# A change to a kernel

A Trainium2 kernel in raw Bass. Each change is traced through the code before it is run; then its result is given, and at the end why.

## The inputs

From the reference program:

~~~python
kernel_name = 'mk_decoder_preln_d2_seqx_r8_95ce6c'
~~~

The reference program's inputs, by name, type and shape:

~~~text
x: float32 [64, 128, 128]
ctx_512: float32 [64, 77, 64]
L0_attn_Wqkv: float32 [128, 384]
L0_attn_bqkv: float32 [384]
L0_attn_Wout: float32 [128, 128]
L0_attn_bout: float32 [128]
L0_attn_omega: float32 [2, 16, 8, 32]
L0_attn_quad_nodes: float32 [2]
L0_attn_quad_weights: float32 [2]
L0_xattn_Wq: float32 [128, 1024]
L0_xattn_Wk: float32 [64, 1024]
L0_xattn_Wv: float32 [64, 1024]
L0_xattn_Wo: float32 [1024, 128]
L0_xattn_bo: float32 [128]
L0_ffn_wqkv: float32 [2, 128, 1536]
L0_ffn_q_scale: float32 [2, 64]
L0_ffn_k_scale: float32 [2, 64]
L0_ffn_wo: float32 [2, 512, 128]
L0_ffn_ln_g: float32 [2, 128]
L0_ffn_ln_b: float32 [2, 128]
L0_ffn_w1: float32 [2, 128, 682]
L0_ffn_b1: float32 [2, 682]
L0_ffn_w2: float32 [2, 341, 128]
L0_ffn_b2: float32 [2, 128]
L1_attn_norm_weight: float32 [128]
L1_attn_fwd_W_in: float32 [772, 128]
L1_attn_fwd_conv_w: float32 [512, 4]
L1_attn_fwd_conv_b: float32 [512]
L1_attn_fwd_dt_bias: float32 [4]
L1_attn_fwd_A_log: float32 [4]
L1_attn_fwd_D: float32 [4]
L1_attn_fwd_norm_w: float32 [256]
L1_attn_fwd_W_out: float32 [128, 256]
L1_attn_bwd_W_in: float32 [772, 128]
L1_attn_bwd_conv_w: float32 [512, 4]
L1_attn_bwd_conv_b: float32 [512]
L1_attn_bwd_dt_bias: float32 [4]
L1_attn_bwd_A_log: float32 [4]
L1_attn_bwd_D: float32 [4]
L1_attn_bwd_norm_w: float32 [256]
L1_attn_bwd_W_out: float32 [128, 256]
L1_attn_proj_W: float32 [128, 256]
L1_attn_proj_b: float32 [128]
L1_xattn_Wq: float32 [128, 128]
L1_xattn_bq: float32 [128]
L1_xattn_Wk: float32 [64, 128]
L1_xattn_bk: float32 [128]
L1_xattn_Wv: float32 [64, 128]
L1_xattn_bv: float32 [128]
L1_xattn_Wo: float32 [128, 128]
L1_xattn_bo: float32 [128]
L1_ffn_W1: float32 [16, 128, 64]
L1_ffn_b1: float32 [16, 64]
L1_ffn_W2: float32 [16, 64, 128]
L1_ffn_b2: float32 [16, 128]
L1_ffn_Wr: float32 [128, 16]
L1_ffn_br: float32 [16]
~~~

## The kernel

This version passes the check below. Parts that the changes do not touch are left out, as marked.

~~~python
from contextlib import ExitStack
import numpy as np
import concourse.bass as bass
from concourse import mybir
F32 = mybir.dt.float32
ALU = mybir.AluOpType
ACT = mybir.ActivationFunctionType
AX = mybir.AxisListType.X
T = 128
C = 128
LN_EPS = 1e-5
class Steps:
# ... lines 13 to 15 left out
        self.orders = [[(name, lane) for group in groups for lane in ls for name in group.split()] for ls in lanes]
# ... lines 17 to 20 left out
        for sem in self.sems:
            eng.sem_inc(sem, self.per_trip)
    def did(self, name, lane):
        n = lane % len(self.sems)
        order = self.orders[n]
        assert order[self.next[n]] == (name, lane), (order[self.next[n]], name, lane)
        self.next[n] = (self.next[n] + 1) % self.per_trip
        return self.sems[n], 1
    def at(self, name, trip, lane, ago=0):
        n = lane % len(self.sems)
        place = self.orders[n].index((name, lane)) + 1
        return self.sems[n], trip * self.per_trip + (self.per_trip * (1 - ago) + place)
class Batch:
    def __init__(self, base, trip=None, turn=2):
        self.base, self.trip, self.turn, self.lane, self.slot = base, trip, turn, base % 2, base % 4
# ... lines 36 to 44 left out
class Stage:
    def __init__(self, sem, names):
        self.sem, self.names, self.next = sem, names.split(), 0
    def start(self, eng):
        eng.sem_inc(self.sem, 2 * len(self.names))
    def did(self, name):
        assert self.names[self.next] == name, (self.names[self.next], name)
        self.next = (self.next + 1) % len(self.names)
        return self.sem, 1
    def at(self, name, b, ago=0):
        per = len(self.names)
        return self.sem, b.times(per, (2 - ago) * per + self.names.index(name) + 1)
# ... lines 57 to 78 left out
    def sem(self, name):
        self.sems.append(self.nc.alloc_semaphore(f"{self.prefix}_{name}"))
        return self.sems[-1]
# ... lines 82 to 87 left out
def diagonal(buf, blocks, step, width, rows=128):
    whole = buf[:]
    return bass.AP(tensor=whole.tensor, offset=whole.offset,
                   ap=[[whole.ap[0][0], rows], [step, blocks], [1, width]])
def constants(nc, g, block_scope):
    m = Memory(nc, block_scope, "k")
    g.ident = m.sb("ident", [128, 128])
    g.tri = m.sb("tri", [128, 128])
    g.after = m.sb("after", [128, 128])
# ... lines 97 to 101 left out
    with nc.Block() as block:
# ... lines 103 to 107 left out
        def _(pool):
            for i, (buf, value) in enumerate([(g.ident, 0.0), (g.shift, 0.0), (g.tri, 1.0), (g.after, 1.0),
# ... lines 110 to 112 left out
            pool.affine_select(out=g.ident[:], in_=g.ident[:], compare_op=ALU.not_equal, fill=1.0,
# ... lines 114 to 126 left out
def both(m, name, shape):
    return [m.sb(f"{name}{lane}", shape) for lane in (0, 1)]
def row_statistics(v, vec, trip, l, stats, mv, carrier, src):
    v.bn_stats(stats, src).then_inc(*vec.did("stats", l))
# ... lines 131 to 137 left out
def linear_attention(nc, g):
    H, HD, M, R = 16, 8, 32, 2
    GROUPS, HALVES = 4, 2
    d = g.d
    with ExitStack() as stack:
# ... lines 143 to 168 left out
        loaded, zeroed, prep = m.sem("loaded"), m.sem("zeroed"), m.sem("prep")
# ... lines 170 to 189 left out
        NLOAD, NZERO = 16 * (4 + R + 8 + H), 5
        two = lambda ap: ap.rearrange("p a c -> p (a c)")
        many = lambda ap: ap.rearrange("p i h a t -> p (i h a t)")
        with nc.Block() as block:
            @block.sync
            def _(sp):
# ... lines 196 to 201 left out
                for p in range(4):
                    r = p % 2
                    rows = slice(32 * p, 32 * p + 32)
                    sp.dma_start(node[rows, :], row_bc(d["L0_attn_quad_nodes"][r:r + 1], 32)).then_inc(loaded, 16)
                    sp.dma_start(fweight[rows, 0:1], row_bc(d["L0_attn_quad_weights"][r:r + 1], 32)).then_inc(loaded, 16)
# ... lines 207 to 210 left out
                def step(at):
                    b = at(NORM)
                    if b:
                        src = flat(g.x[:, bass.ds(b.index if b.trip is None else sp.snap(b.index), 1), :])
                        sp.wait_ge(*pool_norm.at("xb", b, ago=2))
                        sp.dma_start(xin[b.lane][:], src).then_inc(x_in[b.lane], 16)
                pipeline(sp, g.NB, LAST + 1, step)
            @block.gpsimd
            def _(gp):
# ... lines 220 to 224 left out
                gp.wait_ge(zeroed, NZERO)
# ... lines 226 to 231 left out
                gp.wait_ge(zeroed, NZERO + 2)
# ... lines 233 to 306 left out
            def _(te):
# ... lines 308 to 311 left out
                te.wait_ge(zeroed, NZERO + 2)
                def scores(b, u):
                    for i2 in (0, 1):
                        for half in range(HALVES):
                            for a in (0, 1):
                                rows = slice(64 * a, 64 * a + 64)
                                mm = te.matmul(score[:, a, 2 * i2 + half], ef[b.lane][rows, 2 * u + i2, half, 1],
                                               ef[b.lane][rows, 2 * u + i2, half, 0], start=True, stop=True)
                    mm.then_inc(*pe_score.did(f"s{u}"))
                def step(at):
                    b = at(FEAT)
                    if b:
# ... lines 324 to 326 left out
                        for a in (0, 1):
                            mm = te.transpose(turned[:, a], qkv[b.lane][:, C * a:C * a + C], g.ident[:])
                        mm.then_inc(*pe_feat.did("qkT"))
                    b = at(LAST)
                    if b:
                        te.wait_ge(*act_out.at("oT", b))
                        for i in range(GROUPS):
                            mm = te.transpose(front[:, T * i:T * i + T], oT[b.lane][:, i], g.ident[:])
# ... lines 335 to 341 left out
                    if b:
# ... lines 343 to 348 left out
                        for half in range(HALVES):
                            for i in range(GROUPS):
                                rows = slice(32 * i, 32 * i + 32)
                                mm = te.matmul(feat[:, i, 2 * T * half:2 * T * half + 2 * T],
                                               omega[rows, half].rearrange("p a r m -> p (a r m)"),
                                               two(qkT[b.lane][rows]), start=True, stop=True)
                        mm.then_inc(*pe_feat.did("f"))
                    b = at(LAST)
                    if b:
                        te.wait_ge(*vec_out.at("att", b))
                        te.transpose(turned[:, 2], att[b.lane][:], g.ident[:]).then_inc(*pe_last.did("attT"))
# ... lines 360 to 370 left out
                    if b:
# ... lines 372 to 375 left out
                        for i in range(GROUPS):
                            for j in range(4):
                                rows = slice(32 * j, 32 * j + 32)
                                mm = te.matmul(feat[rows, 0, T * i:T * i + T], vpad[b.lane][:, 4 * i + j],
# ... lines 380 to 387 left out
                    if b:
# ... lines 389 to 391 left out
                        te.transpose(feat[:, 3, 0:T], xn[b.lane][:], g.ident[:]).then_inc(*pe_norm.did("xnT"))
# ... lines 393 to 492 left out
                pipeline(v, g.NB, LAST + 1, step)
def cross_attention(nc, g):
    H, HD, CD, S = 16, 64, g.d["ctx_512"].shape[2], g.d["ctx_512"].shape[1]
    PAIRS = H // 2
    HB = 6
    d = g.d
    with ExitStack() as stack:
        m = Memory(nc, stack, "ca")
        wqk = m.sb("wqk", [C, PAIRS, 2, CD])
        wvo = m.sb("wvo", [2 * CD, PAIRS, C])
        with ExitStack() as once:
            mo = Memory(nc, once, "cw")
            wq = mo.sb("wq", [C, H * HD])
            wk = mo.sb("wk", [CD, H * HD])
            wv = mo.sb("wv", [CD, H * HD])
            wo = mo.sb("wo", [2 * HD, PAIRS, C])
            wqT = mo.sb("wqT", [2 * HD, PAIRS, C])
            wkT = mo.sb("wkT", [2 * HD, PAIRS, CD])
            wvT = mo.sb("wvT", [2 * HD, PAIRS, CD])
            pw = mo.ps("pw", [128, 4, 512])
            pp = mo.ps("pp", [128, 4, 512])
            loaded, turned, copied, product = (mo.sem(n) for n in ("loaded", "turned", "copied", "product"))
            done = mo.sem("done")
            with nc.Block() as block:
                @block.sync
                def _(sp):
                    sp.dma_start(wq[:], d["L0_xattn_Wq"]).then_inc(loaded, 16)
                    sp.dma_start(wk[:], d["L0_xattn_Wk"]).then_inc(loaded, 16)
                    sp.dma_start(wv[:], d["L0_xattn_Wv"]).then_inc(loaded, 16)
                    sp.dma_start(wo[:], d["L0_xattn_Wo"].rearrange("(j p) n -> p j n", p=128)).then_inc(loaded, 16)
                @block.tensor
                def _(te):
                    te.wait_ge(loaded, 64)
                    for j in range(PAIRS):
                        mm = te.transpose(pw[:, j // 4, C * (j % 4):C * (j % 4) + C], wq[:, 128 * j:128 * j + 128],
                                          g.ident[:])
                    mm.then_inc(turned, 1)
                    for i, w in enumerate((wk, wv)):
                        for j in range(PAIRS):
                            mm = te.transpose(pw[:, 2 + i, CD * j:CD * j + CD], w[:, 128 * j:128 * j + 128],
                                              g.ident[0:CD, 0:CD])
                        mm.then_inc(turned, 1)
                    te.wait_ge(copied, 3)
                    for h in range(H):
                        rows = slice(64 * (h % 2), 64 * (h % 2) + 64)
                        mm = te.matmul(pp[:, h % 2, CD * (h // 2):CD * (h // 2) + CD], wqT[rows, h // 2],
                                       wkT[rows, h // 2], start=True, stop=True)
                    mm.then_inc(product, 1)
                    for h in range(H):
                        rows = slice(64 * (h % 2), 64 * (h % 2) + 64)
                        j = h // 2
                        if h == PAIRS:
                            te.wait_ge(done, 1)
                        bank = 2 + h % 2 if h < PAIRS else h % 2
                        mm = te.matmul(pp[rows, bank, C * (j % 4):C * (j % 4) + C],
                                       wvT[rows, j], wo[rows, j], start=True, stop=True)
                    mm.then_inc(product, 1)
                @block.vector
                def _(v):
                    v.wait_ge(turned, 1)
                    v.tensor_copy(wqT[:].rearrange("p j c -> p (j c)"), pw[:, 0:2].rearrange("p a c -> p (a c)")
                                  ).then_inc(copied, 1)
                    for i, w in enumerate((wkT, wvT)):
                        v.wait_ge(turned, 2 + i)
                        v.tensor_copy(w[:].rearrange("p j c -> p (j c)"), pw[:, 2 + i, 0:PAIRS * CD]
                                      ).then_inc(copied, 1)
                    v.wait_ge(product, 1)
                    v.tensor_scalar(wqk[:].rearrange("p j a c -> p a j c"),
                                    pp[:, 0:2, 0:PAIRS * CD].rearrange("p a (j c) -> p a j c", c=CD),
                                    HD ** -0.5, None, ALU.mult).then_inc(done, 1)
                    v.wait_ge(product, 2)
                    for a in (0, 1):
                        rows = slice(64 * a, 64 * a + 64)
                        for half in (0, 1):
                            bank = 2 + a if half == 0 else a
                            v.tensor_copy(wvo[rows, 4 * half:4 * half + 4],
                                          pp[rows, bank, 0:4 * C].rearrange("p (j c) -> p j c", c=C)
                                          ).then_inc(done, 1)
        bo = m.sb("bo", [T, C])
        eps = m.sb("eps", [128, 1])
# ... lines 573 to 579 stand in the diff
        probT = [m.sb(f"probT{l}", [S, 2, 2, 4, T]) for l in (0, 1)]
        oT = both(m, "oT", [2 * CD, PAIRS, T])
        go_ps = m.ps("go_ps", [128, PAIRS, T])
        turn_ps = m.ps("turn_ps", [128, 2, 4, T])
        score_ps = m.ps("score_ps", [128, 3, 512])
        y_ps = m.ps("y_ps", [128, 512])
        loaded, zeroed = m.sem("loaded"), m.sem("zeroed")
        t_in, c_in = m.lanes("t_in"), m.lanes("c_in")
        vec_norm = Stage(m.sem("vec_norm"), "stats mv xn")
        vec_soft = Stage(m.sem("vec_soft"), "max0 max1 sub0 sub1")
        vec_sum = Stage(m.sem("vec_sum"), "sum rsum")
        vec_out = Stage(m.sem("vec_out"), "x")
        act_norm = Stage(m.sem("act_norm"), "lnv rstd")
        act_turn = Stage(m.sem("act_turn"), "xnT")
        act_key = Stage(m.sem("act_key"), "gT")
        act_soft = Stage(m.sem("act_soft"), "exp")
# ... lines 596 to 609 stand in the diff
        tail_ps = score_ps[:, 2, 0:(H - 2 * HB) * S].rearrange("p (h s) -> p h s", s=S)
        with nc.Block() as block:
            @block.sync
            def _(sp):
                sp.dma_start(bo[:], row_bc(d["L0_xattn_bo"])).then_inc(loaded, 16)
                sp.wait_ge(zeroed, NZERO)
                def step(at):
                    b = at(TURN)
                    if b:
# ... lines 619 to 626 stand in the diff
                        src = d["ctx_512"][bass.ds(index, 1)].rearrange("b s c -> (b s) c")
                        sp.wait_ge(*pe_out.at("o", b, ago=2))
                        sp.dma_start(ctx[b.lane][:], src).then_inc(c_in[b.lane], 16)
# ... lines 630 to 637 stand in the diff
                gp.wait_ge(loaded, 16)
                def step(at):
                    b = at(SUMS)
                    if b:
                        gp.wait_ge(*vec_sum.at("rsum", b))
                        gp.tensor_tensor(prob[b.slot][:], prob[b.slot][:],
                                         sm[b.lane][:, 1].unsqueeze(2).to_broadcast([T, H, S]), ALU.mult
                                         ).then_inc(*pool_prob.did("norm"))
                    b = at(NORM)
                    if b:
                        gp.wait_ge(*vec_norm.at("xn", b))
                        gp.tensor_tensor(one(b), one(b), bo[:], ALU.add).then_inc(*pool_norm.did("xb"))
                pipeline(gp, g.NB, OUT + 1, step, turn=4)
            @block.scalar
            def _(sc):
                sc.preload_act_table_set("natural_log_exp_and_others")
                for stage in (act_norm, act_turn, act_key, act_soft, act_prob, act_out):
                    stage.start(sc)
                sc.wait_ge(zeroed, NZERO)
                def heads(b, u):
                    sc.wait_ge(*pe_prob.at(f"pT{u}", b))
                    sc.activation(probT[b.lane][:, u].rearrange("s a j t -> s (a j t)"),
                                  turn_ps[0:S].rearrange("s a j t -> s (a j t)"), ACT.Copy
                                  ).then_inc(*act_prob.did(f"pT{u}"))
                def step(at):
                    b = at(OUT)
                    if b:
                        sc.wait_ge(*pe_out.at("o", b))
                        sc.activation(oT[b.lane][:].rearrange("p j t -> p (j t)"), go_ps[:].rearrange("p j t -> p (j t)"),
                                      ACT.Copy).then_inc(*act_out.did("oT"))
                    b = at(PROB)
                    if b:
                        sc.wait_ge(*pe_out.at("o", b, ago=2))
                        heads(b, 0)
                    b = at(TURN)
                    if b:
                        sc.wait_ge(*pe_turn.at("xnT", b))
                        sc.activation(xnT[b.lane][:], y_ps[:, C:C + T], ACT.Copy).then_inc(*act_turn.did("xnT"))
                    b = at(KEY)
                    if b:
                        sc.wait_ge(*pe_key.at("g", b))
                        sc.activation(gT[b.lane][:].rearrange("p j t -> p (j t)"), go_ps[:].rearrange("p j t -> p (j t)"),
                                      ACT.Copy).then_inc(*act_key.did("gT"))
                    b = at(PROB)
                    if b:
                        heads(b, 1)
                    b = at(SOFT)
                    if b:
                        sc.wait_ge(*vec_soft.at("sub1", b))
                        sc.activation(prob[b.slot][:], prob[b.slot][:], ACT.Exp).then_inc(*act_soft.did("exp"))
                    b = at(NORM)
                    if b:
                        l = b.lane
                        sc.wait_ge(*vec_norm.at("mv", b))
                        sc.activation(rstd[l][:, 0:1], mv[l][:, 1:2], ACT.Ln, bias=eps[:]).then_inc(*act_norm.did("lnv"))
                        sc.wait_ge(*act_norm.at("lnv", b))
                        sc.activation(rstd[l][:, 1:2], rstd[l][:, 0:1], ACT.Exp, scale=-0.5).then_inc(*act_norm.did("rstd"))
                pipeline(sc, g.NB, OUT + 1, step, turn=4)
            @block.tensor
            def _(te):
                for stage in (pe_turn, pe_key, pe_prob, pe_out):
                    stage.start(te)
                te.wait_ge(zeroed, NZERO)
# ... lines 701 to 707 stand in the diff
                    if b:
                        te.wait_ge(c_in[b.lane], b.loaded())
                        te.wait_ge(*act_prob.at("pT1", b))
                        if at(KEY + 1):
                            te.wait_ge(*act_key.at("gT", at(KEY + 1)))
                        for u in (0, 1):
                            for a in (0, 1):
                                mm = te.matmul(go_ps[CD * a:CD * a + CD, 4 * u:4 * u + 4].rearrange("p j t -> p (j t)"),
                                               ctx[b.lane][:], probT[b.lane][:, u, a].rearrange("s j t -> s (j t)"),
                                               start=True, stop=True)
                        mm.then_inc(*pe_out.did("o"))
                    b = at(PROB)
                    if b:
                        te.wait_ge(*pool_prob.at("norm", b))
                        te.wait_ge(*act_prob.at("pT1", b, ago=1))
                        heads(b, 0)
                    b = at(TURN)
                    if b:
                        te.wait_ge(*vec_norm.at("xn", b))
                        if at(OUT + 1):
                            te.wait_ge(*vec_out.at("x", at(OUT + 1)))
                        te.transpose(y_ps[:, C:C + T], xn[b.lane][:], g.ident[:]).then_inc(*pe_turn.did("xnT"))
                    b = at(KEY)
                    if b:
                        te.wait_ge(*act_turn.at("xnT", b))
                        if at(OUT):
                            te.wait_ge(*act_out.at("oT", at(OUT)))
                        for j in range(PAIRS):
                            mm = te.matmul(go_ps[:, j], wqk[:, j].rearrange("p a c -> p (a c)"), xnT[b.lane][:],
                                           start=True, stop=True)
                        mm.then_inc(*pe_key.did("g"))
                    b = at(PROB)
                    if b:
                        te.wait_ge(*act_prob.at("pT0", b))
                        heads(b, 1)
                    b = at(OUT)
                    if b:
                        te.wait_ge(*act_out.at("oT", b))
                        if at(TURN):
                            te.wait_ge(*act_turn.at("xnT", at(TURN)))
                        elif at(OUT + 1):
                            te.wait_ge(*vec_out.at("x", at(OUT + 1)))
                        for j in range(PAIRS):
                            mm = te.matmul(y_ps[:, 0:C], oT[b.lane][:, j], wvo[:, j], start=(j == 0), stop=(j == PAIRS - 1))
                        mm.then_inc(*pe_out.did("y"))
                    b = at(KEY)
                    if b:
                        te.wait_ge(t_in[b.lane], b.loaded(32))
# ... lines 756 to 764 stand in the diff
            def _(v):
                for stage in (vec_norm, vec_soft, vec_sum, vec_out):
                    stage.start(v)
                v.wait_ge(zeroed, NZERO)
                def step(at):
                    b = at(SOFT)
                    if b:
                        l = b.lane
                        two = lambda ap: ap[:, 0:2 * HB].rearrange("p (a h) -> p a h", a=2)
                        v.wait_ge(*pe_key.at("s", b))
                        v.tensor_reduce(two(mx[l]), wide_ps, AX, ALU.max).then_inc(*vec_soft.did("max0"))
                        v.tensor_reduce(mx[l][:, 2 * HB:H], tail_ps, AX, ALU.max).then_inc(*vec_soft.did("max1"))
                        v.wait_ge(*vec_soft.at("max0", b))
                        v.tensor_tensor(wide(prob[b.slot]), wide_ps,
                                        two(mx[l]).unsqueeze(3).to_broadcast([T, 2, HB, S]), ALU.subtract
                                        ).then_inc(*vec_soft.did("sub0"))
                        v.wait_ge(*vec_soft.at("max1", b))
                        v.tensor_tensor(tail(prob[b.slot]), tail_ps,
                                        mx[l][:, 2 * HB:H].unsqueeze(2).to_broadcast([T, H - 2 * HB, S]), ALU.subtract
                                        ).then_inc(*vec_soft.did("sub1"))
                    b = at(SUMS)
                    if b:
                        l = b.lane
                        v.wait_ge(*act_soft.at("exp", b))
                        v.wait_ge(*pool_prob.at("norm", b, ago=2))
                        v.tensor_reduce(sm[l][:, 0], prob[b.slot][:], AX, ALU.add).then_inc(*vec_sum.did("sum"))
                        v.wait_ge(*vec_sum.at("sum", b))
                        v.reciprocal(sm[l][:, 1], sm[l][:, 0]).then_inc(*vec_sum.did("rsum"))
                    b = at(NORM)
                    if b:
                        l = b.lane
                        v.bn_stats(stats[l][:], one(b)).then_inc(*vec_norm.did("stats"))
                        v.wait_ge(*vec_norm.at("stats", b))
                        v.memset(rstd[l][:, 1:2], 0.0)
                        v.bn_aggr(mv[l][:], stats[l][:]).then_inc(*vec_norm.did("mv"))
                    b = at(OUT)
                    if b:
                        v.wait_ge(*pe_out.at("y", b))
                        v.wait_ge(*pool_norm.at("xb", b))
                        v.tensor_tensor(one(b), one(b), y_ps[:, 0:C], ALU.add).then_inc(*vec_out.did("x"))
                    b = at(NORM)
                    if b:
                        l = b.lane
                        v.wait_ge(*act_norm.at("rstd", b))
                        v.wait_ge(*pe_turn.at("xnT", b, ago=2))
                        v.tensor_scalar(xn[l][:], one(b), mv[l][:, 0:1], rstd[l][:, 1:2], ALU.subtract, ALU.mult
                                        ).then_inc(*vec_norm.did("xn"))
                pipeline(v, g.NB, OUT + 1, step, turn=4)
QK_SCALE = 8.0
ROT_DIM = 64
def shape_tables():
    window, half = 64, np.arange(0, ROT_DIM, 2, dtype=np.float32)
    t = np.arange(T, dtype=np.float32)
    freqs = t[:, None] * (np.float32(1.0) / np.float32(10000.0) ** (half / ROT_DIM))[None, :]
    base = (half + 0.4 * ROT_DIM) / (1.4 * ROT_DIM)
    scale = base[None, :] ** ((t - T // 2) / float(window // 2))[:, None]
    rot = np.zeros((T, 2, 2, ROT_DIM), np.float32)
    for side, s in enumerate((scale * QK_SCALE, 1.0 / scale)):
        rot[:, side, 0] = np.concatenate([np.cos(freqs) * s] * 2, axis=-1)
        rot[:, side, 1] = np.concatenate([-np.sin(freqs) * s, np.sin(freqs) * s], axis=-1)
    return {"rot": rot}
def laid_out(inputs):
    return {"ctx_T": np.ascontiguousarray(np.swapaxes(np.asarray(inputs["ctx_512"]), 1, 2))}
def local_attention(nc, g, layer):
    H, HD = 8, ROT_DIM
    PAIRS, INNER, HALF = H // 2, H * HD, C // 2
    d = g.d
    first = layer == 0
    with ExitStack() as stack:
        m = Memory(nc, stack, f"l{layer}")
        wqkv = m.sb("wqkv", [C, 3, INNER])
        wo = m.sb("wo", [2 * HD, PAIRS, C])
        rot = m.sb("rot", [T, 2, 2, HD])
        qks = m.sb("qks", [T, 2, 2, HD])
        eps, lnscale = m.sb("eps", [128, 1]), m.sb("lnscale", [128, 1])
        stats, mv, rstd = both(m, "stats", [T, 6]), both(m, "mv", [T, 2]), both(m, "rstd", [T, 2])
        stats0, mv0, rstd0 = both(m, "stats0", [T, 6]), both(m, "mv0", [T, 2]), both(m, "rstd0", [T, 2])
        h, h2, hT = both(m, "h", [T, C]), both(m, "h2", [T, C]), both(m, "hT", [C, T])
        sq, rc, rs = (both(m, n, [T, 2, H, HD]) for n in ("sq", "rc", "rs"))
        ss = both(m, "ss", [T, 3, 2 * H])
        val = [m.sb(f"val{i}", [T, H, HD + 1]) for i in range(4)]
        qT, kT = both(m, "qT", [2 * HD, PAIRS, T]), both(m, "kT", [2 * HD, PAIRS, T])
        prob, probT = both(m, "prob", [T, 2, PAIRS, T]), both(m, "probT", [T, 2, PAIRS, T])
# ... lines 848 to 851 left out
        turn_ps = m.ps("turn_ps", [128, 2, PAIRS, T])
        score_ps = m.ps("score_ps", [128, 2, PAIRS, T])
        loaded, zeroed, prep = m.sem("loaded"), m.sem("zeroed"), m.sem("prep")
# ... lines 855 to 874 left out
        NZERO, NLOAD = 6, 16 * 9
        one = lambda ap, b: flat(ap[:, bass.ds(b.index, 1), :])
        wide = lambda ap: ap.rearrange("p a j t -> p (a j t)")
        with nc.Block() as block:
            @block.sync
            def _(sp):
# ... lines 881 to 888 left out
                sp.wait_ge(zeroed, NZERO)
# ... lines 890 to 940 left out
            def _(sc):
# ... lines 942 to 944 left out
                sc.wait_ge(zeroed, NZERO + 4)
                def step(at):
                    b = at(ATT)
                    if b:
                        sc.wait_ge(*pe_att.at("pv", b, ago=2))
                        for a in (0, 1):
                            sc.wait_ge(*pe_att.at(f"pT{a}", b))
                            sc.activation(probT[b.lane][:, a].rearrange("p j t -> p (j t)"),
                                          turn_ps[:, a].rearrange("p j t -> p (j t)"), ACT.Copy).then_inc(*act_att.did(f"pT{a}"))
# ... lines 954 to 960 left out
                    if b:
                        for a, (name, buf) in enumerate((("qT", qT), ("kT", kT))):
                            sc.wait_ge(*pe_score.at(name, b))
                            sc.activation(buf[b.lane][:].rearrange("p j t -> p (j t)"),
                                          turn_ps[:, a].rearrange("p j t -> p (j t)"), ACT.Copy).then_inc(*act_turn.did(name))
                    b = at(QKV)
                    if b:
                        sc.wait_ge(*pe_qkv.at("hT", b))
                        sc.activation(hT[b.lane][:], turn_ps[:, 0, 0], ACT.Copy).then_inc(*act_qkv.did("hT"))
                    b = at(ATT)
                    if b:
                        sc.wait_ge(*pe_att.at("attT", b))
                        sc.activation(attT[b.lane][:].rearrange("p j t -> p (j t)"),
                                      turn_ps[:, 1].rearrange("p j t -> p (j t)"), ACT.Copy).then_inc(*act_att.did("attT"))
                    b = at(SOFT)
                    if b:
                        l = b.lane
                        sc.wait_ge(*vec_max.at("max", b))
                        for a in (0, 1):
                            for j in range(PAIRS):
                                ex = sc.activation(prob[l][:, a, j], prob[l][:, a, j], ACT.Exp, bias=mx[l][:, a, j:j + 1])
                        ex.then_inc(*act_exp.did("exp"))
                    b = at(QKV)
                    if b:
                        sc.wait_ge(*pe_qkv.at("v", b))
                        sc.activation(val[b.slot][:, :, 0:HD], pv_ps[:, 0].rearrange("p (h e) -> p h e", e=HD), ACT.Copy
# ... lines 987 to 1011 left out
            def _(te):
# ... lines 1013 to 1015 left out
                te.wait_ge(zeroed, NZERO + 4)
                def step(at):
                    b = at(ATT)
                    if b:
# ... lines 1020 to 1024 left out
                        for a in (0, 1):
                            for j in range(PAIRS):
                                mm = te.transpose(turn_ps[:, a, j], prob[l][:, a, j], g.ident[:])
                            mm.then_inc(*pe_att.did(f"pT{a}"))
                        for a in (0, 1):
# ... lines 1030 to 1032 left out
                            for j in range(PAIRS):
                                mm = te.matmul(pv_ps[:, a, (HD + 1) * j:(HD + 1) * j + HD + 1], probT[l][:, a, j],
                                               val[b.slot][:, 2 * j + a], start=True, stop=True)
                        mm.then_inc(*pe_att.did("pv"))
                    b = at(SCORE)
                    if b:
# ... lines 1039 to 1042 left out
                        for a, name in enumerate(("qT", "kT")):
                            for j in range(PAIRS):
                                mm = te.transpose(turn_ps[:, a, j], rc[l][:, a, 2 * j:2 * j + 2].rearrange("p h e -> p (h e)"),
                                                  g.ident[:])
                            mm.then_inc(*pe_score.did(name))
                    b = at(QKV)
                    if b:
# ... lines 1050 to 1053 left out
                        te.transpose(turn_ps[:, 0, 0], h[l][:], g.ident[:]).then_inc(*pe_qkv.did("hT"))
                    b = at(ATT)
                    if b:
# ... lines 1057 to 1059 left out
                        for j in range(PAIRS):
                            mm = te.transpose(turn_ps[:, 1, j], att[b.lane][:, 128 * j:128 * j + 128], g.ident[:])
                        mm.then_inc(*pe_att.did("attT"))
                    b = at(SCORE)
                    if b:
# ... lines 1065 to 1067 left out
                        for j in range(PAIRS):
                            for a in (0, 1):
                                rows = slice(HD * a, HD * a + HD)
                                mm = te.matmul(score_ps[:, a, j], qT[l][rows, j], kT[l][rows, j], start=True, stop=True)
# ... lines 1072 to 1093 left out
            def _(v):
# ... lines 1095 to 1099 left out
                def step(at):
                    b = at(SOFT)
                    if b:
# ... lines 1103 to 1105 left out
                        v.tensor_tensor(prob[l][:].rearrange("p a j t -> p (a j) t"),
                                        score_ps[:].rearrange("p a j t -> p (a j) t"),
# ... lines 1108 to 1114 left out
                    if b:
                        l = b.lane
                        v.wait_ge(*vec_max.at("mask", b))
                        v.tensor_reduce(mx[l][:], prob[l][:], AX, ALU.max, negate=True
# ... lines 1119 to 1150 left out
                    if b:
                        l = b.lane
                        tab = lambda trig, part: rot[:, :, trig, part].unsqueeze(2).to_broadcast([T, 2, H, part.stop - part.start])
                        lo, hi, whole = slice(0, HD // 2), slice(HD // 2, HD), slice(0, HD)
# ... lines 1155 to 1173 left out
def gated_mlp(nc, g, layer):
    HID = g.d["L0_ffn_w2"].shape[1]
    CH = -(-HID // 128)
# ... lines 1177 to 1181 left out
    with ExitStack() as stack:
# ... lines 1183 to 1192 left out
        loaded, zeroed = m.sem("loaded"), m.sem("zeroed")
# ... lines 1194 to 1197 left out
        NZERO, NLOAD = 5, 16 * (6 + 2 * CH)
        with nc.Block() as block:
            @block.sync
            def _(sp):
                sp.wait_ge(zeroed, NZERO)
# ... lines 1203 to 1214 left out
                with sp.Fori(0, TRIPS) as trip:
                    for l in (0, 1):
                        b = sp.snap(trip * 4 + 2 * l)
                        src = g.hn[:, bass.ds(b, 2), :]
                        sp.wait_ge(*pe.at("hT", trip, l, ago=1))
                        sp.dma_start(hin[l][:], src).then_inc(h_in[l], 16)
# ... lines 1221 to 1227 left out
            def _(sc):
                act.start(sc)
                sc.wait_ge(zeroed, NZERO)
# ... lines 1231 to 1238 left out
            def _(te):
                pe.start(te)
                te.wait_ge(loaded, NLOAD)
                te.wait_ge(zeroed, NZERO)
                with te.Fori(0, TRIPS) as trip:
                    for l in (0, 1):
                        te.wait_ge(h_in[l], trip * 16 + 16)
                        te.wait_ge(*vec.at("y", trip, l, ago=1))
                        for i in (0, 1):
                            mm = te.transpose(ps[l][:, 3, T * i:T * i + T], hin[l][:, i], g.ident[:])
# ... lines 1249 to 1264 left out
            def _(v):
                vec.start(v)
                v.wait_ge(loaded, NLOAD)
                v.wait_ge(zeroed, NZERO)
# ... lines 1269 to 1297 left out
def mamba(nc, g):
    DIRS, TAPS, NH, HD, DS = 2, 4, 4, 64, 128
    DI = NH * HD
    PAIRS = DI // 128
# ... lines 1302 to 1307 left out
    with ExitStack() as stack:
# ... lines 1309 to 1320 left out
        with ExitStack() as once:
# ... lines 1322 to 1332 left out
            with nc.Block() as block:
                @block.sync
                def _(sp):
# ... lines 1336 to 1339 left out
                    for k, n in enumerate(names):
# ... lines 1341 to 1350 left out
                        heads = slice(NH * k, NH * k + NH)
# ... lines 1352 to 1374 left out
                def _(v):
# ... lines 1376 to 1381 left out
                    for h in range(HEADS):
                        v.tensor_scalar(ddiag[:, h], g.ident[:], dcol[:, h:h + 1], None, ALU.mult).then_inc(kept, 1)
                    bank = lambda b: pw[:, b].rearrange("p (a c) -> p a c", c=128)
                    v.wait_ge(turned, 1)
                    for k in range(DIRS):
                        for j in range(TAPS):
                            src = bank(4 * k + j)
                            v.tensor_scalar(wx[:, k, j].rearrange("p (a c) -> p a c", c=128), src[:, 0:2], nw[:, 0:1],
                                            None, ALU.mult).then_inc(kept, 1)
                            v.tensor_scalar(wbc[:, k, j], src[:, 2:4], nw[:, 0:1], None, ALU.mult).then_inc(kept, 1)
# ... lines 1392 to 1402 left out
                def _(te):
                    KEPT = HEADS + 2 * DIRS * TAPS
                    te.wait_ge(tap, DIRS * 4 * TAPS)
                    for k in range(DIRS):
                        for j in range(TAPS):
                            for a in range(4):
                                mm = te.transpose(pw[:, 4 * k + j, 128 * a:128 * a + 128], tapped[:, k, a, j], g.ident[:])
                    mm.then_inc(turned, 1)
                    te.wait_ge(kept, KEPT)
                    for k in range(DIRS):
                        for a in range(PAIRS):
                            te.transpose(pw[:, 0, 128 * (2 * k + a):128 * (2 * k + a) + 128], win[:, k, a], g.ident[:])
                        te.transpose(pw[:, 1, NH * k:NH * k + NH], wind[:, k], g.ident[0:NH, 0:NH])
                        mm = te.transpose(pw[:, 2, C * k:C * k + C], proj[:, k], g.ident[:])
# ... lines 1417 to 1439 left out
        zeroed = m.sem("zeroed")
# ... lines 1441 to 1452 left out
        with nc.Block() as block:
            @block.sync
            def _(sp):
                with sp.Fori(0, TRIPS) as trip:
                    for l in (0, 1):
                        src = flat(g.x[:, bass.ds(sp.snap(trip * 2 + l), 1), :])
                        sp.wait_ge(*vec.at("xb", trip, l, ago=1))
                        sp.dma_start(xin[l][:], src).then_inc(x_in[l], 16)
# ... lines 1461 to 1529 left out
            def _(te):
# ... lines 1531 to 1534 left out
                def turn(trip):
                    for l in (0, 1):
                        te.wait_ge(*vec_ahead.at("xn", trip, l))
                        te.transpose(ps[l][:, 1, 0:T], xn[l][:], g.ident[:]).then_inc(*pe_ahead.did("xT", l))
                def mix(trip, more):
# ... lines 1540 to 1572 left out
                    for l in (0, 1):
                        te.wait_ge(*act.at("sz", trip, l))
                        te.wait_ge(*vec.at("m", trip, l))
                        for h in range(HEADS):
                            rows = slice(64 * (h % 2), 64 * (h % 2) + 64)
                            mm = te.matmul(ps[l][rows, 2, T * (h // 2):T * (h // 2) + T],
# ... lines 1579 to 1692 left out
def context_attention(nc, g):
    H, HD, CD, S = 16, 8, g.d["ctx_512"].shape[2], g.d["ctx_512"].shape[1]
    GROUPS = 4
    SCALE = float(HD) ** -0.5
    d = g.d
    with ExitStack() as stack:
        m = Memory(nc, stack, "xa")
        wq, wk, wv, wo = m.sb("wq", [C, C]), m.sb("wk", [CD, C]), m.sb("wv", [CD, C]), m.sb("wo", [C, C])
# ... lines 1701 to 1706 left out
        ctxT, kT = both(m, "ctxT", [CD, S]), both(m, "kT", [C, S])
        kblock = both(m, "kblock", [C, 4, S])
        vpad = [m.sb(f"vpad{i}", [128, H, 32]) for i in range(4)]
        prob, probT = both(m, "prob", [T, H, S]), both(m, "probT", [128, H, T])
# ... lines 1711 to 1713 left out
        score_ps = m.ps("score_ps", [128, GROUPS, 512])
# ... lines 1715 to 1717 left out
        loaded, zeroed, prep, scaled, made = (m.sem(n) for n in ("loaded", "zeroed", "prep", "scaled", "made"))
# ... lines 1719 to 1730 left out
        pe_key = Stage(m.sem("pe_key"), "qkv s")
# ... lines 1732 to 1736 left out
        NZERO, NLOAD = 6, 8 * 16
        one = lambda b: flat(g.x[:, bass.ds(b.index, 1), :])
        with nc.Block() as block:
            @block.sync
            def _(sp):
                for buf, src in ((wq, d["L1_xattn_Wq"]), (wk, d["L1_xattn_Wk"]), (wv, d["L1_xattn_Wv"]),
# ... lines 1743 to 1745 left out
                    sp.dma_start(buf[:], src).then_inc(loaded, 16)
                def step(at):
                    b = at(TURN)
                    if b:
                        index = b.index if b.trip is None else sp.snap(b.index)
                        src = d["ctx_T"][bass.ds(index, 1)].rearrange("b c s -> (b c) s")
                        sp.wait_ge(*pe_key.at("qkv", b, ago=2))
                        sp.dma_start(ctxT[b.lane][:], src).then_inc(c_in[b.lane], 16)
                pipeline(sp, g.NB, OUT + 2, step, turn=4)
            @block.gpsimd
            def _(gp):
# ... lines 1757 to 1760 left out
                gp.wait_ge(zeroed, NZERO)
# ... lines 1762 to 1772 left out
                def step(at):
                    b = at(KEY)
                    if b:
                        l = b.lane
                        gp.wait_ge(*act_key.at("kT", b))
                        gp.wait_ge(*pe_key.at("s", b, ago=2))
                        gp.tensor_tensor(kblock[l][:], kT[l][:].unsqueeze(1).to_broadcast([C, 4, S]),
                                         gmask[:].unsqueeze(2).to_broadcast([C, 4, S]), ALU.mult).then_inc(*pool_key.did("kb"))
# ... lines 1781 to 1786 left out
            def _(sc):
# ... lines 1788 to 1790 left out
                sc.wait_ge(zeroed, NZERO + 4)
# ... lines 1792 to 1794 left out
                def heads(b, u):
                    sc.wait_ge(*pe_prob.at(f"pT{u}", b))
                    sc.activation(probT[b.lane][0:S, 8 * u:8 * u + 8].rearrange("p h t -> p (h t)"),
                                  prob_ps[0:S].rearrange("p h t -> p (h t)"), ACT.Copy).then_inc(*act_prob.did(f"pT{u}"))
                def step(at):
# ... lines 1800 to 1809 left out
                    if b:
                        l = b.lane
                        sc.wait_ge(*pe_key.at("qkv", b))
                        sc.activation(qT[l][:], qkv_ps[:, 0:T], ACT.Identity, bias=bq[:, 0:1], scale=SCALE
                                      ).then_inc(*act_key.did("qT"))
                        sc.activation(kT[l][:], qkv_ps[:, T:T + S], ACT.Identity, bias=bk[:, 0:1]
# ... lines 1816 to 1824 left out
                    if b:
                        sc.wait_ge(*vec_soft.at("sub", b))
                        sc.activation(prob[b.lane][:], prob[b.lane][:], ACT.Exp).then_inc(*act_soft.did("exp"))
# ... lines 1828 to 1836 left out
            def _(te):
                for stage in (pe_turn, pe_key, pe_prob, pe_out):
                    stage.start(te)
                te.wait_ge(zeroed, NZERO + 4)
                te.wait_ge(loaded, NLOAD)
                def heads(b, u):
                    for h in range(8):
                        mm = te.transpose(prob_ps[0:S, h], prob[b.lane][:, 8 * u + h], g.ident[:])
                    mm.then_inc(*pe_prob.did(f"pT{u}"))
                def step(at):
                    b = at(OUT)
                    if b:
# ... lines 1849 to 1852 left out
                        for i in range(GROUPS):
                            for j in range(4):
                                mm = te.matmul(out_ps[32 * j:32 * j + 32, T * i:T * i + T], vpad[b.slot][0:S, 4 * i + j],
                                               probT[l][0:S, 4 * i + j], start=True, stop=True)
# ... lines 1857 to 1863 left out
                    if b:
# ... lines 1865 to 1872 left out
                        te.matmul(qkv_ps[:, T:T + S], wk[:], ctxT[l][:], start=True, stop=True)
                        te.matmul(qkv_ps[0:S, 2 * T:2 * T + C], ctxT[l][:], wv[:], start=True, stop=True
                                  ).then_inc(*pe_key.did("qkv"))
                    b = at(OUT)
                    if b:
# ... lines 1878 to 1880 left out
                        for i in range(GROUPS):
                            mm = te.transpose(score_ps[:, 0, T * i:T * i + T], oT[b.lane][:, i], g.ident[:])
# ... lines 1883 to 1888 left out
                    if b:
                        te.wait_ge(*vec_out.at("att", b))
                        te.transpose(out_ps[:, 0:T], att[b.lane][:], g.ident[:]).then_inc(*pe_out.did("attT"))
                    b = at(KEY)
                    if b:
# ... lines 1894 to 1897 left out
                        for i in range(GROUPS):
                            rows = slice(32 * i, 32 * i + 32)
                            mm = te.matmul(score_ps[:, i, 0:4 * S], qT[l][rows], kblock[l][rows].rearrange("p h s -> p (h s)"),
                                           start=True, stop=True)
                        mm.then_inc(*pe_key.did("s"))
# ... lines 1903 to 1909 left out
                    if b:
# ... lines 1911 to 1913 left out
                        te.transpose(qkv_ps[:, 3 * T:4 * T], xn[b.lane][:], g.ident[:]).then_inc(*pe_turn.did("xnT"))
                pipeline(te, g.NB, OUT + 2, step, turn=4)
            @block.vector
            def _(v):
# ... lines 1918 to 1920 left out
                v.wait_ge(zeroed, NZERO + 4)
                v.wait_ge(prep, 2)
                v.tensor_reduce(gmask[:], hmask[:].rearrange("p (i h) -> p h i", h=4), AX, ALU.add).then_inc(made, 1)
                def step(at):
                    b = at(SOFT)
                    if b:
                        l = b.lane
                        scores = score_ps[:, :, 0:4 * S].rearrange("p a (h s) -> p a h s", s=S)
                        four = lambda ap: ap.rearrange("p (a h) -> p a h", a=4)
                        v.wait_ge(*pe_key.at("s", b))
# ... lines 1931 to 1939 left out
                    if b:
# ... lines 1941 to 1943 left out
                        v.tensor_tensor(prob[l][:].rearrange("p (a h) s -> p a h s", a=4), scores,
                                        four(mx[l][:]).unsqueeze(3).to_broadcast([T, 4, 4, S]), ALU.subtract
# ... lines 1946 to 1954 left out
                    if b:
                        v.wait_ge(*pe_key.at("qkv", b))
                        v.wait_ge(*act_key.at("kT", b))
                        v.tensor_tensor(vpad[b.slot][0:S, :, 0:HD], qkv_ps[0:S, 2 * T:2 * T + C].rearrange("p (h e) -> p h e", e=HD),
                                        bv[0:S].rearrange("p (h e) -> p h e", e=HD), ALU.add).then_inc(*vec_key.did("v"))
                    b = at(OUT)
                    if b:
                        l = b.lane
                        pvT = score_ps[:, 0].rearrange("p (h e) -> p h e", e=32)
# ... lines 1964 to 1981 left out
def experts(nc, g):
    E, HID, K = 16, 64, 2
    N = E * HID
    CH = N // 128
    LOW, HIGH = -3.0e38, 3.0e38
    d = g.d
    with ExitStack() as stack:
# ... lines 1989 to 2006 left out
        turn_ps = m.ps("turn_ps", [128, CH, T])
        gate_ps = m.ps("gate_ps", [128, 512])
        y_ps = m.ps("y_ps", [128, 512])
        loaded, zeroed = m.sem("loaded"), m.sem("zeroed")
# ... lines 2011 to 2016 left out
        act_out = Stage(m.sem("act_out"), "gT hT0 hT1")
        pe_turn = Stage(m.sem("pe_turn"), "xnT")
        pe_route = Stage(m.sem("pe_route"), "r h")
        pe_out = Stage(m.sem("pe_out"), "gT hT0 hT1 y")
# ... lines 2021 to 2023 left out
        NZERO, NLOAD = 5, 6 * 16
        one = lambda b: flat(g.x[:, bass.ds(b.index, 1), :])
        with nc.Block() as block:
# ... lines 2027 to 2055 left out
            def _(sc):
# ... lines 2057 to 2059 left out
                sc.wait_ge(zeroed, NZERO)
                def step(at):
# ... lines 2062 to 2069 left out
                    if b:
                        l = b.lane
                        sc.wait_ge(*pe_out.at("gT", b))
                        sc.activation(gateT[l][:], gate_ps[0:E, 0:T], ACT.Copy).then_inc(*act_out.did("gT"))
                        for u in (0, 1):
                            sc.wait_ge(*pe_out.at(f"hT{u}", b))
                            sc.activation(hidT[l][:, 4 * u:4 * u + 4].rearrange("p j t -> p (j t)"),
                                          turn_ps[:, 4 * u:4 * u + 4].rearrange("p j t -> p (j t)"), ACT.Relu
# ... lines 2078 to 2084 left out
            def _(te):
# ... lines 2086 to 2088 left out
                def step(at):
                    b = at(OUT)
                    if b:
# ... lines 2092 to 2094 left out
                        te.transpose(gate_ps[0:E, 0:T], gate[l][:], g.ident[:]).then_inc(*pe_out.did("gT"))
                    b = at(TURN)
                    if b:
                        te.wait_ge(*vec_norm.at("xn", b))
                        te.wait_ge(*act_turn.at("xnT", b, ago=1))
                        te.transpose(xn_ps[:, 0:T], xn[b.lane][:], g.ident[:]).then_inc(*pe_turn.did("xnT"))
# ... lines 2101 to 2112 left out
                    if b:
                        l = b.lane
                        te.wait_ge(*pool_hid.at("hid", b))
                        for u in (0, 1):
                            for j in range(4 * u, 4 * u + 4):
                                mm = te.transpose(turn_ps[:, j], hid[l][:, 2 * j:2 * j + 2].rearrange("p e h -> p (e h)"),
                                                  g.ident[:])
                            mm.then_inc(*pe_out.did(f"hT{u}"))
                        te.wait_ge(*act_out.at("gT", b))
# ... lines 2122 to 2130 left out
            def _(v):
# ... lines 2132 to 2134 left out
                v.wait_ge(zeroed, NZERO)
                def step(at):
# ... lines 2137 to 2170 left out
                    if b:
                        l = b.lane
                        v.wait_ge(*vec_route.at("left", b))
                        v.wait_ge(*pe_out.at("gT", b, ago=2))
# ... lines 2175 to 2218 left out
~~~

## The check

Each version is built for the chip and then run in the instruction-level simulator with its race detector on. The run must end, and the outputs must be finite and agree with the reference within bounds. A version can fail by a data race, a semaphore race, a deadlock, NaN or inf, wrong values, a read of memory that it has not written, or a refusal by the build. The simulator fills memory that was never written with NaN and refuses most reads of bytes that still belong to an earlier tile.

## Change 1, to the kernel above

~~~diff
--- before.py
+++ after.py
@@ -573,7 +573,7 @@
         stats, mv, rstd = both(m, "stats", [T, 6]), both(m, "mv", [T, 2]), both(m, "rstd", [T, 2])
         xn, xnT = both(m, "xn", [T, C]), both(m, "xnT", [C, T])
         ctx = both(m, "ctx", [S, CD])
-        ctxT = both(m, "ctxT", [2 * CD, 2, S])
+        ctxT = both(m, "ctxT", [2 * CD, S])
         gT = both(m, "gT", [2 * CD, PAIRS, T])
         prob = [m.sb(f"prob{i}", [T, H, S]) for i in range(4)]
         mx, sm = both(m, "mx", [T, H]), both(m, "sm", [T, 2, H])
@@ -596,14 +596,15 @@
         act_prob = Stage(m.sem("act_prob"), "pT0 pT1")
         act_out = Stage(m.sem("act_out"), "oT")
         pe_turn = Stage(m.sem("pe_turn"), "xnT")
-        pe_key = Stage(m.sem("pe_key"), "g s")
+        pe_key = Stage(m.sem("pe_key"), "g odd s")
         pe_prob = Stage(m.sem("pe_prob"), "pT0 pT1")
         pe_out = Stage(m.sem("pe_out"), "o y")
         pool_norm = Stage(m.sem("pool_norm"), "xb")
         pool_prob = Stage(m.sem("pool_prob"), "norm")
         NORM, TURN, KEY, SOFT, SUMS, PROB, OUT = range(7)
-        NZERO = 3
+        NZERO = 1
         one = lambda b: flat(g.x[:, bass.ds(b.index, 1), :])
+        place = lambda a, j: HB * a + j if j < HB else 2 * HB + 2 * a + j - HB
         wide = lambda buf: buf[:, 0:2 * HB].rearrange("p (a h) s -> p a h s", a=2)
         tail = lambda buf: buf[:, 2 * HB:H]
         wide_ps = score_ps[:, 0:2, 0:HB * S].rearrange("p a (h s) -> p a h s", s=S)
@@ -619,8 +620,8 @@
                         index = b.index if b.trip is None else sp.snap(b.index)
                         src = d["ctx_T"][bass.ds(index, 1)].rearrange("b c s -> (b c) s")
                         sp.wait_ge(*pe_key.at("s", b, ago=2))
-                        sp.dma_start(ctxT[b.lane][0:CD, 0], src).then_inc(t_in[b.lane], 16)
-                        sp.dma_start(ctxT[b.lane][CD:2 * CD, 1], src).then_inc(t_in[b.lane], 16)
+                        sp.dma_start(ctxT[b.lane][0:CD], src).then_inc(t_in[b.lane], 16)
+                        sp.dma_start(ctxT[b.lane][CD:2 * CD], src).then_inc(t_in[b.lane], 16)
                     b = at(SUMS)
                     if b:
                         index = b.index if b.trip is None else sp.snap(b.index)
@@ -630,8 +631,6 @@
                 pipeline(sp, g.NB, OUT + 1, step, turn=4)
             @block.gpsimd
             def _(gp):
-                for l in (0, 1):
-                    gp.memset(ctxT[l][:], 0.0).then_inc(zeroed, 1)
                 gp.memset(eps[:], LN_EPS).then_inc(zeroed, 1)
                 pool_norm.start(gp)
                 pool_prob.start(gp)
@@ -701,7 +700,7 @@
                 def heads(b, u):
                     for a in (0, 1):
                         for j in range(4):
-                            mm = te.transpose(turn_ps[0:S, a, j], prob[b.slot][:, 2 * (4 * u + j) + a], g.ident[:])
+                            mm = te.transpose(turn_ps[0:S, a, j], prob[b.slot][:, place(a, 4 * u + j)], g.ident[:])
                     mm.then_inc(*pe_prob.did(f"pT{u}"))
                 def step(at):
                     b = at(OUT)
@@ -756,9 +755,15 @@
                         te.wait_ge(*act_key.at("gT", b))
                         if at(SOFT):
                             te.wait_ge(*vec_soft.at("sub1", at(SOFT)))
-                        for j in range(PAIRS):
-                            mm = te.matmul(score_ps[:, j // 3, 2 * S * (j % 3):2 * S * (j % 3) + 2 * S], gT[b.lane][:, j],
-                                           ctxT[b.lane][:].rearrange("p a s -> p (a s)"), start=True, stop=True)
+                        for i in range(PAIRS):
+                            for a, j in ((0, i), (1, (i + HB) % PAIRS)):
+                                rows, q = slice(CD * a, CD * a + CD), place(a, j)
+                                if (a, j) == (0, HB):
+                                    te.wait_ge(*pe_key.at("odd", b))
+                                mm = te.matmul(score_ps[:, q // HB, S * (q % HB):S * (q % HB) + S], gT[b.lane][rows, j],
+                                               ctxT[b.lane][rows], start=True, stop=True)
+                                if (a, j) == (1, PAIRS - 1):
+                                    mm.then_inc(*pe_key.did("odd"))
                         mm.then_inc(*pe_key.did("s"))
                 pipeline(te, g.NB, OUT + 1, step, turn=4)
             @block.vector
~~~

### Trace

1. The hunks, in order.
- `ctxT` becomes `[2*CD, S]` per lane instead of `[2*CD, 2, S]`.
- `pe_key` gains a name, "g odd s", so three counts per batch. `NZERO` goes from 3 to 1. A lambda `place(a, j)` gives the position of a head.
- The two `ctxT` DMAs now target rows 0:CD and CD:2*CD of the one plane, both on `t_in`.
- The two GpSimd memsets of `ctxT` go.
- `heads` on TensorE reads `prob` at `place(a, 4u+j)`.
- The score loop goes from 8 matmuls of 128 rows to 16 of CD rows, into banks 0, 1 and 2 of `score_ps`, with an increment and a wait on "odd" inside.

2. Shapes. `gT` holds `[2*CD, PAIRS, T]` copied from `go_ps`, which has 128 partitions, so CD is 64. `score_ps[:, 0:2, 0:HB*S]` fits a 512-column bank, so 6*S ≤ 512. The matmul takes `gT[b.lane][rows, j]`, 64 rows by T=128, and `ctxT[b.lane][rows]`, 64 rows by S. Both start at partition 0 (a=0) or 64 (a=1). The output is `[128, S]` at column `S*(q%HB)`, ending at most at 6*S, inside one bank. An odd S gives an fp32 start that is still 4-byte aligned, which is all the Trainium skill's SBUF page asks of an operand. Legal.

3. Initialisation of `ctxT`. Old code needed zeros in the off-diagonal planes. Now `sp.dma_start(ctxT[b.lane][0:CD], src)` and `ctxT[b.lane][CD:2*CD]` write all 128 rows by S columns. The destination is `[64, S]`, and the source "(b c) s" is also `[64, S]`. TensorE reads after `te.wait_ge(t_in[b.lane], b.loaded(32))`, two increments of 16, as two DMAs give. Only the full total is waited for. No unwritten byte is read.

4. `zeroed`. The only remaining increment in the printed Pool block is `gp.memset(eps[:], LN_EPS).then_inc(zeroed, 1)`. The old count was 2 memsets + 1 = 3; the new one is 1. The waits on SP, ScalarE, TensorE and VectorE all use `NZERO`, thus 1, which is reached. `eps` is still ordered before the Ln activation. No deadlock and no early pass.

5. The first DMA into `ctxT` no longer has a memset before it. Is there a second writer to order against? None is left; reuse of a lane waits on `pe_key.at("s", b, ago=2)`.

6. Positions. `place(0, 0..5)` = 0..5, `place(1, 0..5)` = 6..11, `place(0, 6)`=12, `place(0, 7)`=13, `place(1, 6)`=14, `place(1, 7)`=15. That is a permutation of 0..15. The bank is q//6: a=0, j<6 in bank 0; a=1, j<6 in bank 1; the four others in bank 2 at q%6 = 0..3. `wide_ps` reads 6 heads each of banks 0 and 1 into `prob` positions 0..11; `tail_ps` reads 4 heads of bank 2 into 12..15. So score q lands at `prob` position q.

7. Does anything still assume head order 2j+a? `mx`, `sm`, the Exp and the Pool multiply are all per position. `heads` writes `turn_ps[0:S, a, j]` from `place(a, 4u+j)`: the same (a, j) as before. For u=1, a=1, j=2: `place(1, 6)` = 14, where the score of (1,6) went. `probT` and the "o" matmul are therefore unchanged in meaning. `gT` rows 64a hold half a of pair j, since `wqk` is laid out p j a c, so the contraction with the plain context gives the same score as the zero-padded one.

8. Order of the score loop, as (a, j):bank.
- i=0: (0,0):0, (1,6):2.
- i=1: (0,1):0, (1,7):2, then the increment "odd".
- i=2: (0,2):0, (1,0):1. i=3: (0,3):0, (1,1):1. i=4: (0,4):0, (1,2):1. i=5: (0,5):0, (1,3):1.
- i=6: wait "odd", (0,6):2, (1,4):1.
- i=7: (0,7):2, (1,5):1, then the increment "s".

9. Rows 0-63 and rows 64-127 are different row tiles, which can run at once. The Trainium skill's PSUM page says that two writes from different row tiles of one tiling mode into one bank and quadrant collide unless software orders them. Do two meet? Bank 0 is written only by a=0, bank 1 only by a=1. Bank 2 gets (1,6) and (1,7), then (0,6) and (0,7). Between them stands `te.wait_ge(*pe_key.at("odd", b))`, and its increment is attached to (1,7) itself, so it fires on completion. (1,6) was issued before (1,7), and the TensorE page says matmuls end in program order. Bank 2 is safe within a batch.

10. Bank 2 across batches: (0,7) of batch b, then (1,6) of b+1. The latter stands behind `te.wait_ge(*vec_soft.at("sub1", at(SOFT)))`, and SOFT there is batch b, one stage past KEY. "sub1" follows VectorE's wait for "s" of b, so the earlier matmuls are complete. The same line orders VectorE's reads of banks 0 to 2 before the new writes.

11. Count of `pe_key`. `start` adds 2*3 = 6. Batch 0: g brings 7, odd 8, s 9. `at("g")` gives 2*3+0+1 = 7, `at("odd")` 8, `at("s")` 9; `at("s", ago=2)` gives 3, met by the start. For batch 1 the values are 10, 11, 12; batch 2's `ago=2` wait is 9, which is batch 0's "s". The assertion in `did` sees g, odd, s in emission order: g in the first KEY part, odd at i=1, s after the loop. The body of `b.times` is left out, but it receives `per` and so scales with 3. All increments come from TensorE in order, so no other increment can meet a wait.

12. Can the self-wait hang? (1,7) is issued ten matmuls before the wait and depends on nothing later. It closes. The `ctxT` reload relies on "s", attached to (1,5); (0,7) on the other row tile was issued earlier and completes no later by the same in-order statement.

13. Flags. Each matmul has `start=True, stop=True`. A later one clears bits across its bank, not data, and nothing accumulates in these banks. Earlier columns survive.

14. Reuse of `gT`: ScalarE rewrites a lane after "g" of batch b, which TensorE issued after the scores of b-2. In-order completion covers both row tiles.

15. Weighing. The riskiest new access is the write of (0,6) into bank 2 after row tile 1 wrote it; the wait on "odd" closes it. Head permutation, counts and initialisation all agree. No fault was found, so a pass is forecast.

Verdict before the run: it passes the check (chance of passing: 93 in 100).

### Result

The version passed the check. It also gave the right result on a Trainium2 chip.

## Why change 1 passed

A near version failed with a data race:

~~~text
PsumBankConflict: PSUM bank conflict (core 0): PE WRITE(ca_score_ps) and the earlier PE WRITE(ca_score_ps) both use PSUM bank 6, partitions 0-31, and nothing orders them: the earlier instruction is PE instruction #3270 and engine PE is only synchronized with PE instructions through #3266. PSUM collision: two Tensor Engine matmuls from different row tiles (stationary operands at SBUF partitions 64 and 0, tiling mode 64x128) write the same PSUM bank quadrant (partitions 0-127 and 0-127) without ordering. The PE array runs different row tiles of one tiling mode concurrently; on trn2 this is NRT error 1004 (PSUM_COLLISION) at 4 or more fp32 columns per matmul and silently wrong sums at 1-2 colum [cut]
~~~

From that version to this one:

~~~diff
--- before.py
+++ after.py
@@ -597,5 +597,5 @@
         act_out = Stage(m.sem("act_out"), "oT")
         pe_turn = Stage(m.sem("pe_turn"), "xnT")
-        pe_key = Stage(m.sem("pe_key"), "g s")
+        pe_key = Stage(m.sem("pe_key"), "g odd s")
         pe_prob = Stage(m.sem("pe_prob"), "pT0 pT1")
         pe_out = Stage(m.sem("pe_out"), "o y")
@@ -759,6 +759,10 @@
                             for a, j in ((0, i), (1, (i + HB) % PAIRS)):
                                 rows, q = slice(CD * a, CD * a + CD), place(a, j)
+                                if (a, j) == (0, HB):
+                                    te.wait_ge(*pe_key.at("odd", b))
                                 mm = te.matmul(score_ps[:, q // HB, S * (q % HB):S * (q % HB) + S], gT[b.lane][rows, j],
                                                ctxT[b.lane][rows], start=True, stop=True)
+                                if (a, j) == (1, PAIRS - 1):
+                                    mm.then_inc(*pe_key.did("odd"))
                         mm.then_inc(*pe_key.did("s"))
                 pipeline(te, g.NB, OUT + 1, step, turn=4)
~~~

The easiest place to break is the third bank of `score_ps`. Each score matmul now contracts only `CD` rows, so a=0 and a=1 use different row tiles. Bank 0 gets only a=0 and bank 1 only a=1, but `place` puts (1,6), (1,7), (0,6) and (0,7) all in bank 2.

The rule comes from the Trainium skill's PSUM page and from the message: writes from different row tiles of one tiling mode into one bank and quadrant collide unless software orders them.

The loop issues (1,6) and (1,7) at i=0 and i=1. The increment `mm.then_inc(*pe_key.did("odd"))` rides on (1,7), and `te.wait_ge(*pe_key.at("odd", b))` stands before (0,6). The skill's in-order completion of matmuls covers (1,6). Across batches, the wait on "sub1" orders bank 2.

The near version differs only by that name, wait and increment. Its run stopped with two PE writes to `ca_score_ps` in PSUM bank 6, stationary operands at partitions 64 and 0, synchronized only through #3266 when the earlier write is #3270. Bank 6 is likely the third bank of `score_ps`, and the pair is likely (1,6) or (1,7) against (0,6); the message names neither.

The kernel before the change contracted all 128 rows of `gT` against a zero-padded `ctxT`, so it had no second row tile here.

The trace in hindsight. The forecast was right, and step 9 decided it, with step 10 for the next batch and step 11 for the counts.

Step 12 is false in "(1,7) is issued ten matmuls before the wait". It is the fourth matmul; i=2 to i=5 add eight, and the wait follows directly. The conclusion that it cannot hang still holds.

Step 11 leaned on the left-out body of `b.times`. The pass bears it out for these inputs. The near version's message confirms the row tiles at 64 and 0, and the chip's right result was reported separately from the simulator's pass.

To carry over. When a full-row matmul is split into half-row matmuls on different row tiles, list which row tile writes each PSUM bank and quadrant, and require a wait on the earlier tile's completion or an explicit drain wherever two tiles share one.
